# A change to a kernel

A Trainium2 kernel in raw Bass. Each change is traced through the code before it is run; then its result is given, and at the end why.

## The inputs

From the reference program:

~~~python
kernel_name = 'mk_seq_preln_d2_jaxref_r8_5ddeb3'
~~~

The reference program's inputs, by name, type and shape:

~~~text
L0_attn_hidden_states: float32 [2, 1024, 128]
L0_attn_q_w: float32 [128, 128]
L0_attn_k_w: float32 [128, 128]
L0_attn_v_w: float32 [128, 128]
L0_attn_b_w: float32 [128, 4]
L0_attn_qc_w: float32 [128, 1, 4]
L0_attn_kc_w: float32 [128, 1, 4]
L0_attn_vc_w: float32 [128, 1, 4]
L0_attn_fir_w1: float32 [128, 1, 1]
L0_attn_fir_w3: float32 [128, 1, 3]
L0_attn_fir_w7: float32 [128, 1, 7]
L0_attn_fir_w31: float32 [128, 1, 31]
L0_attn_mlp_w1: float32 [224, 128]
L0_attn_mlp_b1: float32 [128]
L0_attn_mlp_w2: float32 [128, 24]
L0_attn_mlp_b2: float32 [24]
L0_attn_gate_log_temp: float32 [4]
L0_attn_onorm_w: float32 [32]
L0_attn_o_w: float32 [128, 128]
L0_ffn_router_w: float32 [8, 128]
L0_ffn_router_b: float32 [8]
L0_ffn_gate_w: float32 [8, 512, 128]
L0_ffn_up_w: float32 [8, 512, 128]
L0_ffn_down_w: float32 [8, 128, 512]
L1_attn_Wq: float32 [128, 128]
L1_attn_bq: float32 [128]
L1_attn_Wk: float32 [128, 128]
L1_attn_bk: float32 [128]
L1_attn_Wv: float32 [128, 128]
L1_attn_bv: float32 [128]
L1_attn_Wo: float32 [128, 128]
L1_attn_bo: float32 [128]
L1_ffn_Wr: float32 [8, 128]
L1_ffn_W1: float32 [8, 128, 512]
L1_ffn_b1: float32 [8, 512]
L1_ffn_Wo: float32 [512, 128]
L1_ffn_bo: float32 [128]
L1_ffn_gamma: float32 [128]
L1_ffn_beta: float32 [128]
~~~

## The kernel

This version passes the check below. Parts that the changes do not touch are left out, as marked.

~~~python
import numpy as np
import concourse.bass as bass
import concourse.mybir as mybir
from concourse.alu_op_type import AluOpType as ALU
F32 = mybir.dt.float32
BF16 = mybir.dt.bfloat16
I32 = mybir.dt.int32
ACT = mybir.ActivationFunctionType
X = mybir.AxisListType.X
P = 128
B, L, D = 2, 1024, 128
T = B * L
NT = T // P
NTB = L // P
BLK = 512
NB = T // BLK
TPB = BLK // P
class Arena:
    def __init__(self, nc, words):
        self.t, self.words, self.top = nc.alloc_sbuf_tensor("arena", [P, words], F32), words, 0
# ... lines 21 to 41 left out
class Core:
    def __init__(self, nc):
        self.nc, self.mem, self.named = nc, {}, {}
        self.pe, self.dve, self.act, self.pool, self.sp = nc.tensor, nc.vector, nc.scalar, nc.gpsimd, nc.sync
# ... lines 46 to 62 left out
    def sb(self, name, shape, dtype=F32):
        self.mem[name] = self.arena.take(shape, dtype)
        return self.mem[name]
    def load(self, name, source, shape, dtype=F32):
        self.loads.on(self.sp.dma_start(self.sb(name, shape, dtype)[:], source), 16)
# ... lines 68 to 70 left out
def norm_dve(c, x, eps, landed):
# ... lines 72 to 84 left out
    for t in range(NT):
        dve.tensor_scalar(xn[:, t, :], x[:, t, :], mv[:, t, 0:1], rs[:, t:t + 1],
                          ALU.subtract, ALU.mult).then_inc(c.sem("n_row"), 1)
def norm_pe(c, banks):
    pe, ps, k, xn, ident = c.pe, c.psum, c.turn, c.mem["xn"], c.mem["ident"]
# ... lines 90 to 96 left out
def norm_act(c, banks, out_at):
    act, ps, k, rs = c.act, c.psum, c.turn, c.mem["rs"]
    act.wait_ge(c.sem("n_var"), k + 1)
    act.activation(rs[:], rs[:], ACT.Sqrt).then_inc(c.sem("n_root"), 1)
    for b in range(NB):
        act.wait_ge(c.sem("n_turned"), NB * k + b + 1)
        act.copy(out_at(b), ps[:, banks[b % len(banks)], :]).then_inc(c.sem("n_xnt"), 1)
# ... lines 104 to 110 left out
    pe, ps, xnT, lt, S = c.pe, c.psum, c.mem["xnT"], c.mem["lt"], c.sem
# ... lines 112 to 124 left out
    pe, ps, s, S = c.pe, c.psum, c.mem, c.sem
# ... lines 126 to 138 left out
def route_act(c, name):
    c.act.wait_ge(c.sem(name + "_gap"), 1)
    c.act.activation(c.mem["l2"][:], c.mem["l2"][:], ACT.Exp).then_inc(c.sem(name + "_gexp"), 1)
def route_dve(c, name, bias, top):
    s, dve, own, ps, S = c.mem, c.dve, c.own_dve, c.psum, c.sem
# ... lines 144 to 146 left out
    for k in range(top):
        dve.tensor_copy(s["values"][:, 0:2, k * NT:(k + 1) * NT], s["number"][:])
# ... lines 149 to 151 left out
    if bias is not None:
        dve_step(c, dve.tensor_tensor(lo[:], lg, bias[:].unsqueeze(1).broadcast_to([P, NT, NE]), ALU.add))
    else:
        dve_step(c, dve.tensor_copy(lo[:], lg))
    mine = lo[:].unsqueeze(3).broadcast_to([P, NT, NE, NE])
    other = lo[:].unsqueeze(2).broadcast_to([P, NT, NE, NE])
    dve.tensor_tensor(cmp[:], other, mine, ALU.is_gt)
    dve_step(c, dve.tensor_tensor(eq[:], other, mine, ALU.is_equal))
    lower = s["lower_b"][:].unsqueeze(1).broadcast_to([P, NT, NE * NE])
# ... lines 161 to 164 left out
    dve.tensor_scalar(sel[:], rank[:], float(top), None, ALU.is_lt).then_inc(S(name + "_chosen"), 1)
    dve.wait_ge(c.own_pool.sem, c.filled)
    before, total = ps[:, 3, 0:NT * NE], ps[:, 4, 0:NT * NE]
    masks = [first]
    own.on(dve.tensor_scalar(first[:], rank[:], 0.0, None, ALU.is_equal))
    if top == 2:
# ... lines 171 to 176 left out
        dve.tensor_tensor(l2[:], l2[:], l1[:], ALU.subtract).then_inc(S(name + "_gap"), 1)
# ... lines 178 to 185 left out
    count = a[:, 2 * NT, :].unsqueeze(2).broadcast_to([P, NE, NT])
    more, tiles, begin, end, below = (s[n] for n in ("more", "tiles", "begin", "end", "below"))
    dve_step(c, dve.tensor_tensor(more[:], count, s["mult"][:].unsqueeze(1).broadcast_to([P, NE, NT]), ALU.is_gt))
    dve_step(c, dve.tensor_reduce(tiles[:], more[:], X, ALU.add))
    dve_step(c, dve.tensor_tensor(below[:], s["lower"][:].rearrange("p (a b) -> p a b", b=NE),
                                  tiles[:].unsqueeze(1).broadcast_to([P, NE, NE]), ALU.mult))
    dve_step(c, dve.tensor_reduce(begin[:], below[:], X, ALU.add))
    own.on(dve.tensor_tensor(end[:], begin[:], tiles[:], ALU.add))
    dve_step(c, dve.tensor_scalar(begin[:], begin[:], float(P), None, ALU.mult))
    row, pick2, rowf, whole = (s[n] for n in ("row", "pick2", "rowf", "whole"))
    dve_step(c, dve.tensor_tensor(row[:], a[:, NT:2 * NT, :], begin[:].unsqueeze(1).broadcast_to([P, NT, NE]), ALU.add))
# ... lines 197 to 206 left out
    n, TC, values = tiles_of(top), top * NT, s["values"]
    flat = lambda v: v.rearrange("p k t -> p (k t)")
    if top == 2:
        dve.wait_ge(S(name + "_gexp"), 1)
        g, rest = s["g"], s["rest"]
        part = lambda c0: values[:, c0, :].rearrange("p (k t) -> p k t", k=top)
# ... lines 213 to 215 left out
        dve_step(c, dve.tensor_copy(part(2), g[:]))
        dve_step(c, dve.tensor_tensor(rest[:, 0], g[:], part(2), ALU.subtract))
        dve_step(c, dve.tensor_copy(part(3), rest[:, 0]))
        dve_step(c, dve.tensor_tensor(part(4), rest[:, 0], part(3), ALU.subtract))
    C = values.shape[1]
    at_lane, at_tile, carry = s["at_lane"], s["at_tile"], s["carry"]
    step = 2 * TPB
    for q in range(0, TC, step):
        r = slice(q, q + step)
        own.on(dve.tensor_tensor(at_lane[:, r, :], flat(s["lane_b"])[:, r].unsqueeze(2).broadcast_to([P, step, P]),
                                 s["lanes_b"][:].unsqueeze(1).broadcast_to([P, step, P]), ALU.is_equal))
        dve_step(c, dve.tensor_tensor(at_tile[:, r, :], flat(s["tile_b"])[:, r].unsqueeze(2).broadcast_to([P, step, n]),
                                      s["tiles_b"][:].unsqueeze(1).broadcast_to([P, step, n]), ALU.is_equal))
        dve.tensor_tensor(carry[:, r], at_tile[:, r, :].unsqueeze(2).broadcast_to([P, step, C, n]),
                          values[:, :, r].rearrange("p c k -> p k c").unsqueeze(3).broadcast_to([P, step, C, n]),
                          ALU.mult).then_inc(S(name + "_carry"), 1)
    after, owner, expert = s["after"], s["owner"], s["expert"]
    dve_step(c, dve.tensor_tensor(after[:], s["index"][:].unsqueeze(2).broadcast_to([1, n, NE]),
                                  end[0:1, :].unsqueeze(1).broadcast_to([1, n, NE]), ALU.is_ge))
    dve_step(c, dve.tensor_reduce(owner[:], after[:], X, ALU.add))
    dve.tensor_scalar(expert[:], owner[:], float(NE - 1), None, ALU.min).then_inc(S(name + "_owned"), 1)
# ... lines 237 to 267 left out
def experts_pe(c, name, top, gated):
    pe, ps, m, S = c.pe, c.psum, c.mem, c.sem
# ... lines 270 to 281 left out
    def step(turn, k):
# ... lines 283 to 290 left out
        if d.there:
            ed = bass.ds(expert_of(c, pe, d.t), 1) if gated else slice(0, 1)
# ... lines 293 to 311 left out
    dve, ps, m, S = c.dve, c.psum, c.mem, c.sem
# ... lines 313 to 356 left out
def experts_act(c, name, top, gated):
    act, ps, m, S = c.act, c.psum, c.mem, c.sem
# ... lines 359 to 361 left out
    def step(turn, k):
# ... lines 363 to 369 left out
        if g.there:
            act.wait_ge(hturned, g.t + 1)
            act.copy(ht[:], ps[:, 4, :]).then_inc(hcopied, 1)
    steps(act, n, step)
def experts_pool(c, name, top, gated, src, dst):
    pool, m, S = c.pool, c.mem, c.sem
# ... lines 376 to 379 left out
    add = dict(compute_op=ALU.add) if gated else {}
# ... lines 381 to 410 left out
def results_sp(c, name, top, rows):
    for k in range(SLOTS):
        c.sp.wait_ge(c.sem(f"{name}_stored{k}"), 16 * (tiles_of(top) // SLOTS))
    for n in range(NB):
        at = slice(n * TPB, (n + 1) * TPB)
        c.sp.dma_start(c.mem["e_back"][:, at, :],
                       rows[n * BLK:(n + 1) * BLK].rearrange("(t p) d -> p t d", p=P)).then_inc(c.sem(f"{name}_back{n}"), 16)
def sorted_memory(c, w, top, up):
# ... lines 419 to 425 left out
    c.load("index", w["index"][0:n].unsqueeze(0), [1, n])
    for name, shape in (("lo", [P, NT, NE]), ("rank", [P, NT, NE]),
# ... lines 428 to 436 left out
        c.sb(name, shape)
    c.sb("lt", [NE, NB, BLK])
    C = 5 if top == 2 else 2
    for name, shape in (("cmp", [P, NT, NE, NE]), ("eq", [P, NT, NE, NE]), ("lower_b", [P, NE * NE]), ("at_lane", [P, top * NT, P]), ("at_tile", [P, top * NT, n]), ("carry", [P, top * NT, C, n]),
                        ("values", [P, C, top * NT]), ("lanes_b", [P, P]), ("tiles_b", [P, n]), ("lane_b", [P, top, NT]),
                        ("tile_b", [P, top, NT])):
        c.sb(name, shape, BF16)
    for name, shape in (("rest", [P, 2, top, NT]), ("found", [P, C, n])):
        c.sb(name, shape)
    c.sb("source", [P, n], I32)
    c.sb("target", [P, n], I32)
    c.sb("whole", [P, 2, top, NT], I32)
    c.sb("e_from", [P, SLOTS], I32)
    c.sb("e_to", [P, SLOTS], I32)
    c.sb("expert", [1, n], I32)
# ... lines 452 to 455 left out
def ffn0_memory(c, w):
# ... lines 457 to 459 left out
    c.sb("e_down", [P, NE, F])
# ... lines 461 to 498 left out
def ffn1_memory(c, w):
# ... lines 500 to 503 left out
    c.sb("e_down", [P, 1, F])
    c.sb("f1_off", [P, NT])
    c.sb("e_bias", [P, NE, F])
def ffn1_sp(c, w, x, out):
    for name in ("up", "down", "bias"):
        source = w["f1_" + name]
        c.sp.dma_start(c.mem["e_" + name][:], source.partition_broadcast(P) if name == "bias" else source).then_inc(c.sem("f1_weights"), 16)
    c.weights = 48
    rows_out_sp(c, "f1", 1)
    results_sp(c, "f1", 1, c.rows_y[1])
    for n in range(NB):
        c.sp.wait_ge(c.sem("f1_done"), n + 1)
        c.sp.dma_start(block_of(out, n), x[:, n * TPB:(n + 1) * TPB, :]).then_inc(c.sem("out"), 16)
    c.sp.wait_ge(c.sem("out"), 16 * NB)
def ffn1_dve(c, x):
    m, dve, own, S = c.mem, c.dve, c.own_dve, c.sem
    bc = lambda v, k: m[v][:].unsqueeze(1).broadcast_to([P, k, D])
    norm_dve(c, x, 1e-5, None)
    dve.wait_ge(c.loads.sem, c.loads.n)
    logits_dve(c, "f1")
    route_dve(c, "f1", None, 1)
    y, bn, mv, rs, off, back = m["xn"], m["bn"], m["mv"], m["rs"], m["f1_off"], m["e_back"]
    dve.wait_ge(S("f1_rows"), 16)
    dve_step(c, dve.tensor_tensor(y[:], y[:], bc("f1_bo", NT), ALU.add))
    experts_dve(c, "f1", 1, False)
    dve_step(c, dve.tensor_tensor(x[:], x[:], bc("f1_beta", NT), ALU.add))
    for n in range(NB):
        dve.wait_ge(S(f"f1_back{n}"), 16)
        yb = y[:, n * TPB:(n + 1) * TPB, :]
        dve_step(c, dve.tensor_tensor(yb, yb, back[:, n * TPB:(n + 1) * TPB, :], ALU.add))
        for t in range(n * TPB, (n + 1) * TPB):
            own.on(dve.bn_stats(bn[:, t, :], y[:, t, :]))
        dve.wait_ge(own.sem, own.n)
        for t in range(n * TPB, (n + 1) * TPB):
            own.on(dve.bn_aggr(mv[:, t, :], bn[:, t, :]))
    dve.wait_ge(own.sem, own.n)
    dve.tensor_scalar(rs[:], mv[:, :, 1], 1e-12, None, ALU.add).then_inc(S("f1_var"), 1)
    dve.wait_ge(S("f1_root"), 1)
    dve_step(c, dve.reciprocal(rs[:], rs[:]))
    dve.scalar_tensor_tensor(off[:], mv[:, :, 0], -1.0, rs[:], ALU.mult, ALU.mult).then_inc(S("f1_off"), 1)
    for n in range(NB):
        at = slice(n * TPB, (n + 1) * TPB)
        dve.wait_ge(S("f1_scaled"), n + 1)
        dve_step(c, dve.tensor_tensor(back[:, at, :], back[:, at, :], bc("f1_gamma", TPB), ALU.mult))
        dve.tensor_tensor(x[:, at, :], x[:, at, :], back[:, at, :], ALU.add).then_inc(S("f1_done"), 1)
def ffn1_act(c):
    m, act, S = c.mem, c.act, c.sem
    y, back, rs, off = m["xn"], m["e_back"], m["rs"], m["f1_off"]
    norm_act(c, (6, 7), xnt_block(c))
    experts_act(c, "f1", 1, False)
    act.wait_ge(S("f1_var"), 1)
    act.activation(rs[:], rs[:], ACT.Sqrt).then_inc(S("f1_root"), 1)
    act.wait_ge(S("f1_off"), 1)
    for t in range(NT):
        z = act.activation(back[:, t, :], y[:, t, :], ACT.Identity, scale=rs[:, t:t + 1], bias=off[:, t:t + 1])
        if t % TPB == TPB - 1:
            z.then_inc(S("f1_scaled"), 1)
def ffn1_pe(c):
    norm_pe(c, (6, 7))
    c.pe.wait_ge(c.loads.sem, c.loads.n)
    logits_pe(c, "f1", c.mem["f1_rw"][:])
    route_pe(c, "f1", 1)
    experts_pe(c, "f1", 1, False)
def ffn1(c, w, x, out):
    ffn1_sp(c, w, x, out)
    ffn1_dve(c, x)
    ffn1_pe(c)
    ffn1_act(c)
    experts_pool(c, "f1", 1, False, c.rows_x[1], c.rows_y[1])
def ffn1_layout(a, out):
    out["f1_rw"] = a["L1_ffn_Wr"].T
    out["f1_up"] = a["L1_ffn_W1"].transpose(1, 0, 2)
    out["f1_bias"] = a["L1_ffn_b1"]
    out["f1_down"] = a["L1_ffn_Wo"].reshape(FC, P, D).transpose(1, 0, 2).reshape(P, 1, F)
    out["f1_bo"], out["f1_gamma"], out["f1_beta"] = a["L1_ffn_bo"], a["L1_ffn_gamma"], a["L1_ffn_beta"]
NH, HD = 16, 8
NG = 4
HG = NH // NG
PAIRS = 7
KR = PAIRS * HD
KA = KR + 3
S1B = 64
QH = L // BLK
U = 2 * NTB
G = B * NG
# ... lines 589 to 595 stand in the diff
    c.load("a1_bcol", w["a1_bcol"], [D, 4])
    c.load("a1_bv", w["a1_bv"].partition_broadcast(P), [P, D])
    c.load("a1_bo", w["a1_bo"].partition_broadcast(P), [P, D])
    c.load("a1_cos", w["a1_cos"], [D, L])
    c.load("a1_sin", w["a1_sin"], [D, L])
    c.sb("a1_part", [P, 4, 3, BLK], BF16)
    c.sb("a1_v", [P, NT, D])
# ... lines 603 to 609 stand in the diff
    c.sb("a1_mn", [P, 2, HG * 4])
    c.sb("a1_ms", [P, 3, 32], BF16)
    c.sb("a1_mt", [P, 3, 32], BF16)
    c.sb("a1_rd", [P, 2, NTB, HG])
# ... lines 614 to 620 stand in the diff
    pe, ps, m, S = c.pe, c.psum, c.mem, c.sem
    xnT, q, kk, va, pt, o = m["xnT"], m["a1_q"], m["a1_k"], m["a1_va"], m["a1_p"], m["a1_o"]
    norm_pe(c, (4, 5))
    pe.wait_ge(c.loads.sem, c.loads.n)
# ... lines 625 to 631 stand in the diff
        bank1, bank2 = banks_of(n)
        pe.matmul(ps[:, bank1, :], m[w1][:], xs, start=True, stop=True)
        pe.matmul(ps[:, bank2, :], m[w2][:], xs, start=True, stop=True).then_inc(S("a1_proj"), 1)
    def project_v(b):
        pe.wait_ge(S("n_xnt"), NB * c.turn + NB)
        for j in range(TPB):
            mm = pe.matmul(ps[:, 3 + b, j * D:(j + 1) * D], xnT[:, (b * TPB + j) * P:(b * TPB + j + 1) * P],
                           m["a1_wv"][:], start=True, stop=True)
        mm.then_inc(S("a1_vp"), 1)
    def max_half(n, half):
        g, qh, h, qt = tile_at(n)
# ... lines 643 to 650 stand in the diff
                pe.wait_ge(S(f"a1_one{g}"), 2 * 16)
            if n >= 2:
                pe.wait_ge(S("a1_red"), n - 1)
        rows = slice(S1B, S1B + KR)
        mm = pe.matmul(ps[:, bank + half, :], q[rows, k, h, (qh * 4 + qt) * P:(qh * 4 + qt + 1) * P],
                       kk[rows, k, h, half * BLK:(half + 1) * BLK], start=True, stop=True)
        if half == 1:
            mm.then_inc(S("a1_s1"), 1)
    def scores(u, h):
        st, qh, kb = u // U, u % U // NTB, u % NTB
        k, n = st % NG, u * HG + h
        if h == 0 and u % U == 0:
            pe.wait_ge(S(f"a1_two{st}"), 2 * 16)
        if h == 0 and kb == 0:
            pe.wait_ge(S(f"a1_mrow{qh}"), 16 * (st + 1))
        if n >= 3:
            pe.wait_ge(S("a1_exp"), n - 2)
        pe.matmul(ps[:, n % 3, :], kk[0:KA, k, h, kb * P:(kb + 1) * P],
                  q[0:KA, k, h, qh * BLK:(qh + 1) * BLK], start=True, stop=True).then_inc(S("a1_s2"), 1)
    def values(u):
        st, qh, kb = u // U, u % U // NTB, u % NTB
        if kb == 0:
            pe.wait_ge(S("a1_va"), st + 1)
            if u >= NTB:
                pe.wait_ge(S("a1_o"), u // NTB)
# ... lines 676 to 682 stand in the diff
        if n >= 2:
            pe.wait_ge(S("a1_at"), n - 1)
        pe.wait_ge(S("a1_red"), TILES)
        pe.wait_ge(S("a1_o"), QH * (n + 1))
        for j in range(NTB):
            mm = pe.transpose(ps[:, 3 + 2 * k + j // TPB, j % TPB * P:(j % TPB + 1) * P],
                              o[:, n * QH + j // TPB, j % TPB * P:(j % TPB + 1) * P], m["ident"][:])
# ... lines 690 to 709 stand in the diff
            scores(u, 2 * i)
            if n is not None:
                max_half(n, 0)
# ... lines 713 to 722 stand in the diff
        pe.wait_ge(S("a1_at"), (b // QH + 1) * NG)
        for j in range(TPB):
            mm = pe.transpose(ps[:, b % 3, j * P:(j + 1) * P], m["xn"][:, b * TPB + j, :], m["ident"][:])
        mm.then_inc(S("a1_att"), 1)
        if b == 2:
            pe.wait_ge(S("a1_ct"), 1)
    for b in range(NB):
        pe.wait_ge(S("a1_ct"), b + 1)
        for j in range(TPB):
            mm = pe.matmul(ps[:, 3 + b, j * D:(j + 1) * D], xnT[:, (b * TPB + j) * P:(b * TPB + j + 1) * P],
                           m["a1_wo"][:], start=True, stop=True)
# ... lines 734 to 740 stand in the diff
        what, b = UNITS1[n]
        lpos, b1, t = (b * BLK) % L, 2 * what, m["a1_t"][:, n]
        bank1, bank2 = banks_of(n)
        dve.wait_ge(S("a1_proj"), n + 1)
        own.on(dve.scalar_tensor_tensor(t[:, 0, :], ps[:, bank1, :], m["a1_bcol"][:, b1:b1 + 1],
                                        m["a1_cos"][:, lpos:lpos + BLK], ALU.add, ALU.mult))
        dve.scalar_tensor_tensor(t[:, 1, :], ps[:, bank2, :], m["a1_bcol"][:, b1 + 1:b1 + 2],
# ... lines 748 to 757 stand in the diff
        if n % 16 == 0 and e >= 2:
            dve.wait_ge(S("a1_mn"), e - 1)
        dve.wait_ge(S("a1_s1"), n + 1)
        dve.tensor_reduce(mx[:, qh, h * 4 + qt:h * 4 + qt + 1],
                          ps[:, bank:bank + 2, :].rearrange("p a b -> p (a b)"), X, ALU.max).then_inc(S("a1_red"), 1)
    def max_rows(e):
        dve.wait_ge(S("a1_split"), e + 1)
        if e:
            dve.wait_ge(S("a1_ms"), 64 * e)
# ... lines 767 to 783 stand in the diff
            max_rows((n - 19) // 16)
    max_rows(2 * G - 1)
    for n in range(G):
        b, g, k = n // NG, n % NG, n % 2
        dve.wait_ge(S("a1_ot"), n + 1)
        sums = ps[:, 3 + 2 * k:5 + 2 * k, :].rearrange("p a b -> p (a b)").rearrange("p (t h d) -> p t h d", t=NTB, d=32)
        dve_step(c, dve.reciprocal(m["a1_rd"][:, k], sums[:, :, :, HD]))
        dve.tensor_tensor(
            m["xn"][:, b * NTB:(b + 1) * NTB, g * 32:(g + 1) * 32].rearrange("p t (h d) -> p t h d", d=HD),
            sums[:, :, :, 0:HD], m["a1_rd"][:, k].unsqueeze(3).broadcast_to([P, NTB, HG, HD]),
            ALU.mult).then_inc(S("a1_at"), 1)
    dve.wait_ge(S("a1_biased"), 1)
    for b in range(NB):
        dve.wait_ge(S("a1_out"), b + 1)
        xb = x[:, b * TPB:(b + 1) * TPB, :]
        own.on(dve.tensor_tensor(xb, xb, ps[:, 3 + b, :].rearrange("p (t d) -> p t d", d=D), ALU.add))
def attn1_act(c):
    act, ps, m, S = c.act, c.psum, c.mem, c.sem
    pt, o = m["a1_p"], m["a1_o"]
    norm_act(c, (4, 5), xnt_block(c))
    act.wait_ge(c.loads.sem, c.loads.n)
    def leading(n):
        if n >= 4:
            act.wait_ge(S(f"a1_st{n - 4}"), 48)
# ... lines 808 to 857 stand in the diff
    for b in range(NB):
        act.wait_ge(S("a1_att"), b + 1)
        act.copy(m["xnT"][:, b * BLK:(b + 1) * BLK], ps[:, b % 3, :]).then_inc(S("a1_ct"), 1)
def pool_step(c, instruction):
    c.own_pool.on(instruction)
    c.pool.wait_ge(c.own_pool.sem, c.own_pool.n)
def attn1_pool(c, x):
    pool, own, m, S = c.pool, c.own_pool, c.mem, c.sem
    va, v, mx, mn, msp = m["a1_va"], m["a1_v"], m["a1_mx"], m["a1_mn"], m["a1_ms"]
    two = float(np.frombuffer(np.array([0x3F803F80], np.uint32).tobytes(), np.float32)[0])
    kwords = m["a1_k"][32:64].rearrange("p g h t -> p (g h t)").bitcast(F32)
    pool.memset(kwords, two).then_inc(S("a1_ones_k"), 1)
    pool.wait_ge(S("a1_ones_k"), 1)
    pool_step(c, pool.memset(va[:], 0.0))
    pool_step(c, pool.memset(va[:, :, :, HD:HD + 1], 1.0))
# ... lines 873 to 879 stand in the diff
        pool.wait_ge(S("a1_r1"), k + 1)
        pool.wait_ge(S("a1_h1"), n + 1)
        pool.tensor_tensor(part[:, 2, :], t[:, 1, :], part[:, 1, :], ALU.subtract).then_inc(S("a1_r2"), 1)
        pool.wait_ge(S("a1_r2"), k + 1)
    def rotate(n):
        what, b = UNITS1[n]
        lpos, t = (b * BLK) % L, m["a1_t"][:, n % 4]
        pool.wait_ge(S("a1_tt"), n + 1)
        pool_step(c, pool.tensor_tensor(t[:, 0, :], t[:, 0, :], m["a1_cos"][:, lpos:lpos + BLK], ALU.mult))
        pool_step(c, pool.tensor_tensor(t[:, 1, :], t[:, 1, :], m["a1_sin"][:, lpos:lpos + BLK], ALU.mult))
        pool.tensor_tensor(t[:, 0, :], t[:, 0, :], t[:, 1, :], ALU.add).then_inc(S("a1_r0"), 1)
        pool.wait_ge(S("a1_r0"), n + 1)
        subtract(n)
    def values(st):
# ... lines 894 to 901 stand in the diff
        pool.wait_ge(S("a1_red"), 16 * (e + 1))
        pool.tensor_scalar(mn[:, 0], mx[:, k, :], -1.0, None, ALU.mult).then_inc(S("a1_mn"), 1)
        pool.wait_ge(S("a1_mn"), e + 1)
        if e:
            pool.wait_ge(S("a1_mc"), e)
        pool_step(c, pool.tensor_copy(msp[:, 0, 0:16], mn[:, 0]))
        pool_step(c, pool.tensor_tensor(mn[:, 1], mn[:, 0], msp[:, 0, 0:16], ALU.subtract))
        pool_step(c, pool.tensor_copy(msp[:, 1, 0:16], mn[:, 1]))
# ... lines 910 to 921 stand in the diff
    rotate(7)
    split_rows(1)
    split_rows(2)
    pool.tensor_tensor(x[:], x[:], m["a1_bo"][:].unsqueeze(1).broadcast_to([P, NT, D]), ALU.add).then_inc(S("a1_biased"), 1)
    pool.wait_ge(S("a1_biased"), 1)
    for e in range(3, 2 * G):
        split_rows(e)
        if e >= 6 and e % 2 == 0 and e // 2 + 1 < G:
            values(e // 2 + 1)
def attn1_sp(c):
    nc, sp, m, S = c.nc, c.sp, c.mem, c.sem
    q, kk, mt = m["a1_q"], m["a1_k"], m["a1_mt"]
    scr = [nc.dram_tensor(f"scr_{n}", [NH, HD, PAIRS, T], BF16, kind="Internal").ap() for n in "qk"]
    scr_m = nc.dram_tensor("scr_m", [2, 3, HG * 4, 4, 32], BF16, kind="Internal").ap()
    def store(n):
        what, b = UNITS1[n]
        to = scr[what].rearrange("h d r t -> (h d) r t")[:, :, b * BLK:(b + 1) * BLK]
# ... lines 939 to 948 stand in the diff
        sp.dma_start((q, kk)[what][base:base + KR, k, :, to],
                     scr[what][k * HG:(k + 1) * HG, :, :, at].rearrange("h d r t -> (d r) h t")).then_inc(S(sem), 16)
    def group(base, g, name):
        k, b = g % NG, g // NG
        for what in (1, 0):
            load(what, base, k, slice(b * L, (b + 1) * L), slice(0, L), name)
    def max_rows(e):
        g, qh = e // 2, e % 2
        sp.wait_ge(S("a1_mc"), e + 1)
        for r in range(4):
            sp.dma_start(scr_m[qh, :, :, r, :].rearrange("a i j -> i a j"), mt[32 * r:32 * r + 16]).then_inc(S("a1_ms"), 16)
        sp.wait_ge(S("a1_ms"), 64 * (e + 1))
        sp.dma_start(q[KR:KA, g % NG, :, qh * BLK:(qh + 1) * BLK],
                     scr_m[qh].rearrange("a (h t) r j -> a h (t r j)", h=HG)).then_inc(S(f"a1_mrow{qh}"), 16)
# ... lines 963 to 972 stand in the diff
    load(0, S1B, 0, block[0], block[0], "a1_first")
    store(3)
    sp.wait_ge(S("a1_st3"), 48)
    load(0, S1B, 0, block[1], block[1], "a1_second")
    for g in range(NG):
        group(0, g, f"a1_two{g}")
        if g + 1 < NG:
            group(S1B, g + 1, f"a1_one{g + 1}")
        if g == 1:
            max_rows(0)
    for n in range(4, 6):
        store(n)
    max_rows(1)
    for n in range(6, 8):
        store(n)
    for n in range(4, 8):
        sp.wait_ge(S(f"a1_st{n}"), 48)
    max_rows(2)
    for e in range(3, 2 * G):
        max_rows(e)
        if e % 2 == 1 and e // 2 + 3 < G:
            g = e // 2 + 3
            sp.wait_ge(S("a1_s1"), 32 * (g - NG + 1))
            group(S1B, g, f"a1_one{g}")
            sp.wait_ge(S("a1_pv"), U * (g - NG + 1))
            group(0, g, f"a1_two{g}")
    for qh in range(2):
        sp.wait_ge(S(f"a1_mrow{qh}"), 16 * G)
def attn1(c, w, x):
    attn1_sp(c)
    attn1_pe(c)
    attn1_act(c)
    attn1_dve(c, x)
    attn1_pool(c, x)
def attn1_layout(a, out):
    swap = np.arange(D).reshape(-1, 2)[:, ::-1].reshape(-1)
    for n in ("q", "k"):
        out[f"a1_w{n}"] = a[f"L1_attn_W{n}"].T
        out[f"a1_w{n}s"] = a[f"L1_attn_W{n}"][swap].T
    out["a1_wv"] = a["L1_attn_Wv"].T
    out["a1_wo"] = a["L1_attn_Wo"].T
    bq, bk = a["L1_attn_bq"], a["L1_attn_bk"]
    out["a1_bcol"] = np.stack([bq, bq[swap], bk, bk[swap]], 1)
    out["a1_bv"], out["a1_bo"] = a["L1_attn_bv"], a["L1_attn_bo"]
    f = np.float32
    inv = (f(1.0) / f(10000.0) ** (np.arange(0, HD, 2, dtype=f) / f(HD))).astype(f)
    ang = np.repeat(np.arange(L, dtype=f)[:, None] * inv[None, :], 2, axis=1).T
    sign = np.where(np.arange(HD) % 2 == 0, f(-1), f(1))[:, None]
    out["a1_cos"] = np.tile(np.cos(ang), (NH, 1)).astype(f)
    out["a1_sin"] = np.tile(np.sin(ang) * sign, (NH, 1)).astype(f)
H0, DK = 4, 32
CH = 32
NCH = L // CH
S6 = 6
PAD = 32
GR = NCH // 4
QT, KTOK, AT, TT, VBTOK, KBTOK = range(6)
EYE, WT, OPS = 0, 1, 2
W_, SUO = 0, (1, 2)
BS, BU, BO = (slice(k * CH, (k + 1) * CH) for k in range(3))
FIRS = ((1, 0, 1), (2, 1, 2), (3, 3, 8))
UNITS = ((5,), (1, 2), (3, 0))
HEADS = [slice(32 * h, 32 * h + 32) for h in range(H0)]
def attn0_memory(c, w):
    for n, shape in (("w3", [D, 3, D]), ("bw", [D, D]), ("w1x", [D, D]), ("w1s", [P, D]), ("w2", [D, 24]),
                     ("b1", [D, 1]), ("tapc", [D, 2, 4]), ("ow", [D, D]), ("onorm", [D, 1]), ("fw1", [D, 1]), ("fw", [P, 44]),
                     ("heads", [P, P]), ("sel", [P, S6, 32]), ("strict", [P, CH]), ("incl", [P, CH]), ("diag", [P, CH])):
        c.load("a0_" + n, w["a0_" + n], shape)
    c.load("a0_b2", w["a0_b2"].partition_broadcast(P), [P, 24])
    c.load("a0_temp", w["a0_temp"].partition_broadcast(P), [P, H0])
    c.load("a0_eye", w["a0_eye"].partition_broadcast(P), [P, CH * CH])
    c.sb("a0_wf", [D, 4, D])
    c.sb("a0_wfir", [P, 44, 32])
    c.sb("a0_eps", [P, 2])
    c.sb("a0_tt", [P, 3, H0])
    c.sb("a0_lo", [P, NT, 24])
    c.sb("a0_m", [P, NT * H0])
    c.sb("a0_zero", [P, P])
    a, m = c.arena, c.mem
    begin = a.top
# ... lines 1053 to 1069 left out
    m["part"] = a.take([P, NB, BLK])
# ... lines 1071 to 1089 left out
def block_sl(n):
    return slice(n * BLK, (n + 1) * BLK)
# ... lines 1092 to 1094 left out
    sp, m, S = c.sp, c.mem, c.sem
# ... lines 1096 to 1116 left out
    pool, m, S = c.pool, c.mem, c.sem
# ... lines 1118 to 1140 left out
def attn0_dve(c, x):
    dve, own, ps, m, S = c.dve, c.own_dve, c.psum, c.mem, c.sem
# ... lines 1143 to 1151 left out
    dve.tensor_tensor(m["a0_wf"][:], m["a0_w3"][:, 0, :].unsqueeze(1).broadcast_to([D, 4, D]),
# ... lines 1153 to 1168 left out
    dve.tensor_tensor(m["a0_wfir"][:], m["a0_fw"][:].unsqueeze(2).broadcast_to([P, 44, 32]),
                      m["a0_diag"][:].unsqueeze(1).broadcast_to([P, 44, 32]), ALU.mult).then_inc(S("a0_wfir"), 1)
# ... lines 1171 to 1180 left out
    for b in range(B):
        for g in range(GR):
# ... lines 1183 to 1185 left out
            dve.tensor_tensor(am[:, b, 4 * g:4 * g + 4, :], prods[:, :, 1, :],
                              m["a0_strict"][:].unsqueeze(1).broadcast_to([P, 4, CH]), ALU.mult)
            dve.tensor_tensor(op[:, 4 * g:4 * g + 4, b, AT, :], prods[:, :, 0, :],
                              m["a0_incl"][:].unsqueeze(1).broadcast_to([P, 4, CH]), ALU.mult).then_inc(S("a0_am"), 1)
        ts = slice(b * L, (b + 1) * L)
# ... lines 1191 to 1193 left out
        if b == 0:
            eye = m["a0_eye"][:].rearrange("p (i j) -> p i j", i=CH).unsqueeze(1).broadcast_to([P, B, CH, CH])
# ... lines 1196 to 1200 left out
    for i in range(1, CH):
        dve_step(c, dve.tensor_tensor(prod[:, :, 0:i, 0:i], asub[:, :, 0:i, i].unsqueeze(2).broadcast_to([P, B, i, i]),
# ... lines 1203 to 1215 left out
    dve.tensor_copy(sbuf[:, :, :, EYE, :].rearrange("p k b i -> p (k b) i"),
                    m["a0_diag"][:].unsqueeze(1).broadcast_to([P, 2 * B, CH])).then_inc(S("a0_begun"), 1)
# ... lines 1218 to 1229 left out
    raw, stt, sqb, fu, part, tmp, lo, mh, wexp = (m[n] for n in ("raw", "stt", "sqb", "fu", "part", "tmp", "a0_lo", "a0_m", "wexp"))
    dve.wait_ge(S("a0_oc"), B * NCH)
    dve.wait_ge(S("a0_f1"), 1)
    for n in range(NB):
# ... lines 1234 to 1237 left out
        dve.tensor_tensor(full, ps[:, n, :], part[:, n, :], ALU.add).then_inc(S("a0_full"), 1)
# ... lines 1239 to 1242 left out
        dve_step(c, dve.tensor_tensor(stt[96:128, n, :], full[96:128], sqb[96:128, n % 2, :], ALU.subtract))
# ... lines 1244 to 1247 left out
    dve_step(c, dve.tensor_tensor(lo[:], ps[:, 0, 0:NT * 24].rearrange("p (t k) -> p t k", k=24),
                                  m["a0_b2"][:].unsqueeze(1).broadcast_to([P, NT, 24]), ALU.add))
    dve_step(c, dve.tensor_tensor(lo4, lo4, g2.unsqueeze(1).unsqueeze(3).broadcast_to([P, NT, H0, S6]), ALU.mult))
    dve_step(c, dve.tensor_reduce(mh[:], lo6, X, ALU.max))
    dve.tensor_tensor(lo6, lo6, mh[:].unsqueeze(2).broadcast_to([P, NT * H0, S6]), ALU.subtract).then_inc(S("a0_lm"), 1)
# ... lines 1253 to 1255 left out
    dve.tensor_tensor(lo6, lo6, mh[:].unsqueeze(2).broadcast_to([P, NT * H0, S6]), ALU.mult).then_inc(S("a0_wts"), 1)
    dve.wait_ge(S("a0_wts"), 1)
    for t in (1, 3):
        dve.tensor_copy(wexp[:, t].rearrange("p s (h d) -> p s h d", h=H0),
                        lo4[:, t].rearrange("p h s -> p s h").unsqueeze(3).broadcast_to([P, S6, H0, DK])).then_inc(S("a0_spread_d"), 1)
# ... lines 1261 to 1292 left out
def attn0_act(c):
    act, own, ps, m, S = c.act, c.own_act, c.psum, c.mem, c.sem
# ... lines 1295 to 1297 left out
    for n in range(NB):
        b, t0, sl, base = n // 2, n % 2 * BLK, block_sl(n), 4 * (n % 2)
        for s in (1, 2):
            act.wait_ge(S("a0_kv"), 2 * n + s)
            act.copy(z2[:, s - 1, b, 3 + t0:3 + t0 + BLK], ps[:, base + s, :]).then_inc(S("a0_z2"), 1)
# ... lines 1303 to 1305 left out
        act.activation(bt[:, sl], ps[:, base + 3, :], ACT.Tanh, scale=0.5)
# ... lines 1307 to 1320 left out
    for n in range(2 * NB):
        act.activation(ps[:, n, :], ps[:, n, :], ACT.Exp, scale=-0.5).then_inc(S("a0_rn"), 1)
    act.wait_ge(S("a0_qk"), 2 * NB)
    for n in range(B * GR):
        act.wait_ge(S("a0_ap"), n + 1)
        act.copy(kbuf[:, n % 2], kk[:, :, n * P:(n + 1) * P]).then_inc(S("a0_kbuf"), 1)
# ... lines 1327 to 1337 left out
    for n in range(NB + 1):
        for i, (s, _, _) in enumerate(FIRS):
# ... lines 1340 to 1346 left out
            if n < NB:
                act.wait_ge(S("a0_firm"), n * 3 + i + 1)
                act.copy(br[:, s, block_sl(n)], ps[:, 5 + (n * 3 + i) % 3, :]).then_inc(S("a0_fir"), 1)
        if n:
            act.wait_ge(S("a0_stat"), k)
            act.copy(m["part"][:, n - 1, :], ps[:, n - 1, :]).then_inc(S("a0_part"), 1)
    g0 = m["a0_tt"][:, 0, :]
    act.wait_ge(S("a0_g0"), 1)
    act.activation(g0, g0, ACT.Exp).then_inc(S("a0_softplus"), 1)
# ... lines 1356 to 1364 left out
    act.copy(sbuf[:, 0, :, OPS:8, :].rearrange("p b k i -> p b (k i)"), op[:, 0].rearrange("p b k i -> p b (k i)")).then_inc(S("a0_sb"), 1)
    negated(0, 0)
    with act.Fori(0, NCH // 2) as i:
        for par in range(2):
# ... lines 1369 to 1371 left out
            act.copy(sbuf[:, 1 - par, :, OPS:8, :].rearrange("p b k i -> p b (k i)"),
# ... lines 1373 to 1377 left out
    for n in range(NB):
# ... lines 1379 to 1383 left out
        act.activation(sqb[96:128, n % 2, :], raw[0:32, n % 2], ACT.Square, scale=float(DK) ** -0.5).then_inc(S("a0_msq"), 1)
# ... lines 1385 to 1390 left out
    act.activation(lo[:], lo[:], ACT.Exp).then_inc(S("a0_lexp"), 1)
    act.wait_ge(S("a0_wts"), 1)
    lo4 = lo[:].rearrange("p t (h s) -> p t h s", h=H0)
    for t in range(NT):
        if t not in (1, 3):
            act.copy(wexp[:, t].rearrange("p s (h d) -> p s h d", h=H0),
                     lo4[:, t].rearrange("p h s -> p s h").unsqueeze(3).broadcast_to([P, S6, H0, DK])).then_inc(S("a0_spread_a"), 1)
# ... lines 1398 to 1402 left out
    def logged(n):
        act.wait_ge(S("a0_ms"), n + 1)
        own.on(act.activation(ps[:, 4 + n, :], ps[:, 4 + n, :], ACT.Ln, bias=m["a0_eps"][:, 1:2], scale=1.0 / DK))
# ... lines 1406 to 1414 left out
    for n in range(NB):
        act.activation(ps[:, 4 + n, :], ps[:, 4 + n, :], ACT.Exp, scale=-0.5).then_inc(S("a0_rr"), 1)
def attn0_pe(c):
    pe, ps, m, S = c.pe, c.psum, c.mem, c.sem
# ... lines 1419 to 1439 left out
    for n in range(B * GR):
# ... lines 1441 to 1445 left out
        for cc in range(4):
            for hs in HEADS:
                cs = slice(cc * CH, (cc + 1) * CH)
                mm = pe.matmul(prods[hs, cc], kbuf[hs, par, 1, cs], kbuf[hs, par, 0:3:2, cs],
                               start=True, stop=True, skip_group_check=True)
        mm.then_inc(S("a0_ap"), 1)
    def statistics(k, s, n, start, stop):
        pe.wait_ge(S("a0_mom"), k + 1)
        for q, moving in enumerate((br[:, s, block_sl(n)], ab[:, k % 2, :], sq[:, k % 2, :], sq[:, k % 2, :])):
            mm = pe.matmul(ps[32 * q:32 * q + 32, n, :], m["a0_sel"][:, s, :], moving,
                           start=start, stop=stop, skip_group_check=True)
# ... lines 1457 to 1460 left out
    for n in range(NB + 1):
        b, t0 = n // 2, n % 2 * BLK
        for i, (_, g0, ng) in enumerate(FIRS):
            if n < NB:
                if n * 3 + i >= 3:
                    pe.wait_ge(S("a0_fir"), n * 3 + i - 2)
                for g in range(ng):
                    for h in range(H0):
                        mm = pe.matmul(ps[32 * h:32 * h + 32, 5 + (n * 3 + i) % 3, :], m["a0_wfir"][:, (g0 + g) * H0 + h, :],
                                       v4[:, h, b, PAD + t0 - 4 * g:PAD + t0 - 4 * g + BLK],
                                       start=g == 0, stop=g == ng - 1, skip_group_check=True)
# ... lines 1472 to 1476 left out
    def make_w(n, par, b):
# ... lines 1478 to 1480 left out
        for hs in HEADS:
            mm = pe.matmul(ps[hs, W_, b * CH:(b + 1) * CH], sbuf[hs, par, b, OPS + KBTOK, :], sbuf[hs, par, b, OPS + TT, :],
                           start=True, stop=True, skip_group_check=True)
        if b == B - 1:
            mm.then_inc(S("a0_w"), 1)
    def make_u(par, b):
        for hs in HEADS:
            pe.matmul(ps[hs, SUO[b], BU], sbuf[hs, par, b, OPS + VBTOK, :], sbuf[hs, par, b, OPS + TT, :],
                      start=True, stop=False, skip_group_check=True)
# ... lines 1490 to 1500 left out
    with pe.Fori(0, NCH // 2) as i:
        for par in range(2):
# ... lines 1503 to 1505 left out
            for b in range(B):
                pe.wait_ge(S("a0_sc"), n * B + b + 1)
                pe.sem_inc(S("unread"), 1)
                for hs in HEADS:
                    mm = pe.matmul(ps[hs, SUO[b], 0:3 * CH], st[hs, b, :], sbuf[hs, par, b, EYE:EYE + 3, :],
                                   start=False, stop=False, skip_group_check=True)
                mm.then_inc(S("a0_u"), 1)
            make_w(n + 1, 1 - par, 0)
            for b in range(B):
# ... lines 1515 to 1517 left out
                for hs in HEADS:
                    mm = pe.matmul(so[hs], uh[hs, b, :], sbuf[hs, par, b, OPS + KTOK:OPS + AT + 1, :],
                                   start=False, stop=True, skip_group_check=True)
# ... lines 1521 to 1629 left out
def common_memory(c, w):
# ... lines 1631 to 1639 left out
    c.act.dma_start(c.rows_y[0].rearrange("(k p) d -> p k d", p=P),
                    c.mem["zero"][:].unsqueeze(1).broadcast_to([P, NT + 1, D])).then_inc(c.sem("zeros"), 16)
# ... lines 1642 to 1681 left out
~~~

## The check

Each version is built for the chip and then run in the instruction-level simulator with its race detector on. The run must end, and the outputs must be finite and agree with the reference within bounds. A version can fail by a data race, a semaphore race, a deadlock, NaN or inf, wrong values, a read of memory that it has not written, or a refusal by the build. The simulator fills memory that was never written with NaN and refuses most reads of bytes that still belong to an earlier tile.

## Change 1, to the kernel above

~~~diff
--- before.py
+++ after.py
@@ -589,7 +589,7 @@
 TILES = 2 * U * G
 AHEAD = 26
 UNITS1 = ((1, 0), (1, 1), (0, 0), (0, 1), (1, 2), (1, 3), (0, 2), (0, 3))
-FAST = 4
+DVE_UNITS = (1, 2)
 def attn1_memory(c, w):
     for n in ("wq", "wqs", "wk", "wks", "wv", "wo"):
         c.load("a1_" + n, w["a1_" + n], [D, D])
@@ -603,7 +603,7 @@
     c.sb("a1_q", [P, NG, HG, L], BF16)
     c.sb("a1_k", [P, NG, HG, L], BF16)
     c.sb("a1_va", [P, NTB, NH, 32])
-    c.sb("a1_p", [P, 2 * HG, BLK])
+    c.sb("a1_p", [P, 3 * HG, BLK])
     c.sb("a1_o", [P, B * NG * QH, BLK])
     c.mem["a1_t"] = c.mem["a1_o"][:, 8:16, :].rearrange("p (n k) t -> p n k t", k=2)
     c.sb("a1_mx", [P, 2, HG * 4])
@@ -614,7 +614,7 @@
 def tile_at(n):
     return n // 32, n % 32 // 16, n % 16 // 4, n % 4
 def banks_of(n):
-    return ((0, 1), (2, 7))[n % 2]
+    return ((0, 1), (2, 7))[n % 2] if n < 6 else ((3, 4), (5, 6))[n % 2]
 def tiles_before(u):
     return [n for n in (2 * u + AHEAD, 2 * u + AHEAD + 1) if n < TILES]
 def attn1_pe(c):
@@ -625,7 +625,9 @@
     def project(n):
         what, b = UNITS1[n]
         pe.wait_ge(S("n_xnt"), NB * c.turn + b + 1)
-        if n >= 2:
+        if n >= 6:
+            pe.wait_ge(S("a1_v"), 2 * (n - 5))
+        elif n >= 2:
             pe.wait_ge(S("a1_tt"), n - 1)
         xs = xnT[:, b * BLK:(b + 1) * BLK]
         w1, w2 = (("a1_wq", "a1_wqs"), ("a1_wk", "a1_wks"))[what]
@@ -643,8 +645,10 @@
         k, bank = g % NG, 3 + 2 * (n % 2)
         if half == 0:
             if n == 0:
-                pe.wait_ge(S("a1_v"), NB)
+                pe.wait_ge(S("a1_tt"), 7)
                 pe.wait_ge(S("a1_first"), 3 * 16)
+            if n == 1:
+                pe.wait_ge(S("a1_tt"), 8)
             if n == 16:
                 pe.wait_ge(S("a1_second"), 16)
             if n >= 32 and n % 32 == 0:
@@ -676,7 +680,7 @@
         pe.wait_ge(S("a1_exp"), u * HG + HG)
         for h in range(HG):
             mm = pe.matmul(ps[32 * h:32 * h + 32, 7, :], va[:, kb, (st % NG) * HG + h, :],
-                           pt[:, (u % 2) * HG + h, :], start=kb == 0, stop=kb == NTB - 1, skip_group_check=True)
+                           pt[:, (u % 3) * HG + h, :], start=kb == 0, stop=kb == NTB - 1, skip_group_check=True)
         mm.then_inc(S("a1_pv"), 1)
     def out_turned(n):
         k = n % 2
@@ -690,20 +694,19 @@
         mm.then_inc(S("a1_ot"), 1)
     project(0)
     project(1)
-    for b in range(NB):
-        project_v(b)
     project(2)
+    project_v(0)
+    project_v(1)
     project(3)
+    project_v(2)
+    project_v(3)
     project(4)
     project(5)
+    project(6)
+    project(7)
     for n in range(AHEAD):
         max_half(n, 0)
         max_half(n, 1)
-        if n == 8:
-            project(6)
-        if n == 12:
-            project(7)
-    pe.wait_ge(S("a1_tt"), 8)
     for u in range(G * U):
         beside = tiles_before(u)
         for i, n in enumerate(beside or (None, None)):
@@ -713,10 +716,11 @@
             scores(u, 2 * i + 1)
             if n is not None:
                 max_half(n, 1)
-            if i == 0 and u:
-                values(u - 1)
+            if i == 0 and u >= 2:
+                values(u - 2)
         if not beside and u >= G * U - G + 1:
             out_turned(u - (G * U - G + 1))
+    values(G * U - 2)
     values(G * U - 1)
     out_turned(G - 1)
     for b in range(NB):
@@ -734,7 +738,7 @@
         mm.then_inc(S("a1_out"), 1)
 def attn1_dve(c, x):
     dve, own, ps, m, S = c.dve, c.own_dve, c.psum, c.mem, c.sem
-    v, mx, msp, mt, part = m["a1_v"], m["a1_mx"], m["a1_ms"], m["a1_mt"], m["a1_part"]
+    mx, msp, mt, part = m["a1_mx"], m["a1_ms"], m["a1_mt"], m["a1_part"]
     norm_dve(c, x, 1e-5, None)
     dve.wait_ge(c.loads.sem, c.loads.n)
     def project(n):
@@ -748,10 +752,13 @@
                                  m["a1_sin"][:, lpos:lpos + BLK], ALU.add, ALU.mult).then_inc(S("a1_tt"), 1)
         dve.wait_ge(S("a1_tt"), n + 1)
         dve.tensor_tensor(t[:, 0, :], t[:, 0, :], t[:, 1, :], ALU.add).then_inc(S("a1_r0"), 1)
-    def project_v(b):
-        dve.wait_ge(S("a1_vp"), b + 1)
-        dve.tensor_tensor(v[:, b * TPB:(b + 1) * TPB, :], ps[:, 3 + b, :].rearrange("p (t d) -> p t d", d=D),
-                          m["a1_bv"][:].unsqueeze(1).broadcast_to([P, TPB, D]), ALU.add).then_inc(S("a1_v"), 1)
+    def subtract(n, third):
+        t, p2 = m["a1_t"][:, n], part[:, n]
+        dve.wait_ge(S(("a1_h0", "a1_h1")[third - 1]), n + 1)
+        if third == 1:
+            dve.tensor_tensor(t[:, 1, :], t[:, 0, :], p2[:, 0, :], ALU.subtract).then_inc(S("a1_r1d"), 1)
+        else:
+            dve.tensor_tensor(p2[:, 2, :], t[:, 1, :], p2[:, 1, :], ALU.subtract).then_inc(S("a1_r2d"), 1)
     def max_tile(n):
         g, qh, h, qt = tile_at(n)
         bank, e = 3 + 2 * (n % 2), 2 * g + qh
@@ -767,17 +774,12 @@
         dve.transpose(mt[:].rearrange("p a b -> p (a b)"), msp[:].rearrange("p a b -> p (a b)")).then_inc(S("a1_mc"), 1)
     project(0)
     project(1)
-    project_v(0)
-    project_v(1)
     project(2)
-    t, p2 = m["a1_t"][:, 2], part[:, 2]
-    dve.wait_ge(S("a1_h0"), 3)
-    dve.tensor_tensor(t[:, 1, :], t[:, 0, :], p2[:, 0, :], ALU.subtract).then_inc(S("a1_r1q"), 1)
-    project_v(2)
-    dve.wait_ge(S("a1_h1"), 3)
-    dve.tensor_tensor(p2[:, 2, :], t[:, 1, :], p2[:, 1, :], ALU.subtract).then_inc(S("a1_r2q"), 1)
+    subtract(1, 1)
+    subtract(2, 1)
+    subtract(1, 2)
+    subtract(2, 2)
     project(3)
-    project_v(3)
     for n in range(TILES):
         max_tile(n)
         if n >= 19 and (n - 19) % 16 == 0:
@@ -808,50 +810,51 @@
         act.wait_ge(S("a1_r0"), n + 1)
         act.copy(m["a1_part"][:, n % 4, 0, :], m["a1_t"][:, n % 4, 0, :]).then_inc(S("a1_h0"), 1)
     def following(n):
-        if n == 2:
-            act.wait_ge(S("a1_r1q"), 1)
+        if n in DVE_UNITS:
+            act.wait_ge(S("a1_r1d"), n)
         else:
-            act.wait_ge(S("a1_r1"), n + 1 if n < 2 else n)
+            act.wait_ge(S("a1_r1"), 1 if n == 0 else n - 1)
         act.copy(m["a1_part"][:, n % 4, 1, :], m["a1_t"][:, n % 4, 1, :]).then_inc(S("a1_h1"), 1)
     def biased(n):
         what, b = UNITS1[n]
         act.wait_ge(S("a1_proj"), n + 1)
-        act.wait_ge(S("a1_r2"), n - 4 + 1 if n < 6 else n - 4)
-        if n == 6:
-            act.wait_ge(S("a1_r2q"), 1)
+        if n - 4 in DVE_UNITS:
+            act.wait_ge(S("a1_r2d"), n - 4)
+        else:
+            act.wait_ge(S("a1_r2"), 1 if n == 4 else n - 5)
         for k, bank in enumerate(banks_of(n)):
             z = act.activation(m["a1_t"][:, n % 4, k, :], ps[:, bank, :], ACT.Identity,
                                bias=m["a1_bcol"][:, 2 * what + k:2 * what + k + 1])
         z.then_inc(S("a1_tt"), 1)
+    def project_v(b):
+        act.wait_ge(S("a1_vp"), b + 1)
+        act.copy(m["a1_v"][:, b * TPB:(b + 1) * TPB, :], ps[:, 3 + b, :].rearrange("p (t d) -> p t d", d=D)).then_inc(S("a1_v"), 1)
     leading(0)
+    following(0)
     leading(1)
-    following(0)
     leading(2)
     following(1)
     following(2)
+    project_v(0)
+    project_v(1)
     leading(3)
+    project_v(2)
+    project_v(3)
     following(3)
-    biased(4)
-    biased(5)
-    leading(4)
-    following(4)
-    biased(6)
-    leading(5)
-    following(5)
-    biased(7)
-    leading(6)
-    following(6)
-    leading(7)
-    following(7)
+    for n in range(4, 8):
+        biased(n)
+    for n in range(4, 8):
+        leading(n)
+        following(n)
     for u in range(G * U):
         for h in range(HG):
             n = u * HG + h
             act.wait_ge(S("a1_s2"), n + 1)
-            if h == 0 and u >= 2:
-                act.wait_ge(S("a1_pv"), u - 1)
-            act.activation(pt[:, (u % 2) * HG + h, :], ps[:, n % 3, :], ACT.Exp, scale=float(HD) ** -0.5).then_inc(S("a1_exp"), 1)
-        if u and u % NTB == 0:
-            act.wait_ge(S("a1_pv"), u)
+            if h == 0 and u >= 3:
+                act.wait_ge(S("a1_pv"), u - 2)
+            act.activation(pt[:, (u % 3) * HG + h, :], ps[:, n % 3, :], ACT.Exp, scale=float(HD) ** -0.5).then_inc(S("a1_exp"), 1)
+        if u > 1 and u % NTB == 1:
+            act.wait_ge(S("a1_pv"), u - 1)
             act.copy(o[:, u // NTB - 1, :], ps[:, 7, :]).then_inc(S("a1_o"), 1)
     act.wait_ge(S("a1_pv"), G * U)
     act.copy(o[:, G * QH - 1, :], ps[:, 7, :]).then_inc(S("a1_o"), 1)
@@ -873,7 +876,7 @@
     pool_step(c, pool.memset(msp[:], 0.0))
     pool.wait_ge(c.loads.sem, c.loads.n)
     def subtract(n):
-        k = n if n < 2 else n - 1
+        k = 0 if n == 0 else n - 2
         t, part = m["a1_t"][:, n % 4], m["a1_part"][:, n % 4]
         pool.wait_ge(S("a1_h0"), n + 1)
         pool.tensor_tensor(t[:, 1, :], t[:, 0, :], part[:, 0, :], ALU.subtract).then_inc(S("a1_r1"), 1)
@@ -894,8 +897,11 @@
         k, b = st % NG, st // NG
         if st >= NG:
             pool.wait_ge(S("a1_pv"), (st - NG + 1) * U)
-        pool.tensor_copy(va[:, :, k * HG:(k + 1) * HG, 0:HD],
-                         v[:, b * NTB:(b + 1) * NTB, k * HG * HD:(k + 1) * HG * HD].rearrange("p t (h d) -> p t h d", d=HD)).then_inc(S("a1_va"), 1)
+        at = slice(k * HG * HD, (k + 1) * HG * HD)
+        pool.tensor_tensor(va[:, :, k * HG:(k + 1) * HG, 0:HD],
+                           v[:, b * NTB:(b + 1) * NTB, at].rearrange("p t (h d) -> p t h d", d=HD),
+                           m["a1_bv"][:, at].rearrange("p (h d) -> p h d", d=HD).unsqueeze(1).broadcast_to([P, NTB, HG, HD]),
+                           ALU.add).then_inc(S("a1_va"), 1)
         pool.wait_ge(S("a1_va"), st + 1)
     def split_rows(e):
         k = e % 2
@@ -910,12 +916,11 @@
         pool.tensor_tensor(msp[:, 2, 0:16], mn[:, 1], msp[:, 1, 0:16], ALU.subtract).then_inc(S("a1_split"), 1)
         pool.wait_ge(S("a1_split"), e + 1)
     subtract(0)
-    subtract(1)
     subtract(3)
+    rotate(4)
     pool.wait_ge(S("a1_v"), NB)
     for st in range(NG):
         values(st)
-    rotate(4)
     rotate(5)
     rotate(6)
     split_rows(0)
@@ -939,10 +944,10 @@
         for third in range(3):
             if third < 2:
                 sp.wait_ge(S(("a1_h0", "a1_h1")[third]), n + 1)
-            elif n == 2:
-                sp.wait_ge(S("a1_r2q"), 1)
+            elif n in DVE_UNITS:
+                sp.wait_ge(S("a1_r2d"), n)
             else:
-                sp.wait_ge(S("a1_r2"), n + 1 if n < 2 else n)
+                sp.wait_ge(S("a1_r2"), 1 if n == 0 else n - 1)
             rows = to[:, 3 * third:min(3 * third + 3, PAIRS), :] if what == 0 else to[:, third:PAIRS:3, :]
             sp.dma_start(rows, m["a1_part"][:, n % 4, third, :].unsqueeze(1).broadcast_to([P, rows.shape[1], BLK])).then_inc(S(f"a1_st{n}"), 16)
     def load(what, base, k, at, to, sem):
@@ -963,10 +968,10 @@
     block = [slice(b * BLK, (b + 1) * BLK) for b in range(QH)]
     store(0)
     store(1)
+    store(2)
     sp.wait_ge(S("a1_ones_k"), 1)
     sp.wait_ge(S("a1_st0"), 48)
     load(1, S1B, 0, block[0], block[0], "a1_first")
-    store(2)
     sp.wait_ge(S("a1_st1"), 48)
     load(1, S1B, 0, block[1], block[1], "a1_first")
     sp.wait_ge(S("a1_st2"), 48)
~~~

### Trace

1. The diff, in order:
   - `FAST` is dropped and `DVE_UNITS = (1, 2)` is added.
   - `a1_p` grows from 8 to 12 rows of 512 fp32.
   - `banks_of` sends units 6 and 7 to banks (3,4) and (5,6).
   - PE `project` waits on `a1_v` for n >= 6.
   - `max_half` waits for `a1_tt` 7 and 8.
   - PE `values` uses `u % 3`, PE order changes, and values lag by two.
   - On DVE, `project_v` goes and `subtract(n, third)` comes with `a1_r1d` and `a1_r2d`.
   - ACT gets new r1/r2 counts, `project_v`, a new order, and new `a1_pv` waits around exp and the `o` copy.
   - Pool changes `k`, adds `a1_bv` inside `values`, and moves `rotate(4)`.
   - SP changes its r2 counts and moves `store(2)`.

2. Space. `a1_p` goes from 16384 to 24576 bytes a partition. The visible attn1 buffers are:
   - weights, columns and tables 12304, part 12288, v 8192
   - q and k 65536, va 16384, p 24576, o 32768, small ones about 900

   Together they come to about 172944 bytes. The shared buffers are partly in left-out lines; x, xn and xnT would be about 24600 more, about 197.5 thousand against about 212,800. The arena size is not printed, so the full total cannot be formed. No printed line shows an overflow.

3. PSUM banks of the projections. Units 0, 2 and 4 use (0,1), and units 1, 3 and 5 use (2,7). `project(2)` waits tt >= 1, `project(3)` tt >= 2, `project(4)` tt >= 3 and `project(5)` tt >= 4, each the reader of the same pair. V blocks use banks 3, 4, 5, 6. `norm_pe` used banks 4 and 5, and `project_v` waits for all NB `n_xnt` copies. `project(6)` on (3,4) waits `a1_v` >= 2, which is ACT's copies of banks 3 and 4. `project(7)` on (5,6) waits >= 4. Each overwrite follows its reader.

4. Does tile 0 overwrite banks 3 and 4 while ACT reads unit 6? `pe.wait_ge(S("a1_tt"), 7)` follows `biased(6)`. Tile 1 takes banks 5 and 6 after tt >= 8. The removed tt >= 8 wait before scores is met inside tile 1, so banks 0 to 2 and 7 are free as well.

5. Is `a1_tt` ordered between its two engines? DVE makes 1 to 4. ACT's `biased(4)` follows `following(3)`, which waits r1 >= 2. That is Pool's `subtract(3)`, after h0 >= 4, after r0 >= 4, after DVE's own wait for tt >= 4. The increments cannot mix. `a1_r0` is ordered the same way: `rotate(4)` waits tt >= 5.

6. Counts of r1 and r2. Pool subtracts units 0, 3, 4, 5, 6, 7, giving totals 1, 2, 3, 4, 5, 6. The formula `1 if n == 0 else n - 1` gives 2 for unit 3 and 6 for unit 7. Pool's k is 0 for unit 0, and 1 for unit 3, waiting for k + 1 = 2. DVE gives r1d 1 for unit 1 and 2 for unit 2, and r2d likewise. `biased(4)` waits r2 >= 1, `biased(5)` r2d >= 1, `biased(6)` r2d >= 2, and `biased(7)` r2 >= 2. All agree with the units they name.

7. Same-engine dependency in DVE `subtract`. The Trainium skill's VectorE page says DRAIN does not make a read after write safe. Third 2 reads `t[:, 1]` that third 1 wrote. It waits h1 >= n + 1, and `following(n)` waits r1d >= n, so the write is complete. Third 1 reads `t[:, 0]` after h0, hence after r0, and its overwrite of `t[:, 1]` follows the add that read it. Both links pass through ACT and close.

8. Start-up order and deadlock.
   - ACT runs leading 0 (r0 1), following 0 (Pool r1 1), leading 1 and 2 (DVE projects 0 to 2), then following 1 and 2 (DVE r1d).
   - DVE then gets h1 2 and 3 and reaches `project(3)`; PE needed only tt >= 2 for it.
   - ACT copies V blocks 0 and 1, leads 3, copies 2 and 3, and follows 3 through Pool.
   - `biased(4)` to `biased(7)` need proj 5 to 8, of which PE needs tt 4 and `a1_v` 4, both already made.
   - Pool sits in `rotate(4)` for h0 >= 5, given by `leading(4)` after r0 >= 5 and `a1_st0` >= 48. SP's `store(0)` needs h0, h1 and r2 of unit 0 only.
   - `leading(5)` waits r0 >= 6, from `rotate(5)`, which runs after `values(0..3)`, and these need only `a1_v` 4.

   No cycle.

9. Does ACT wait for something behind `split_rows(0)`? `following(7)` needs `rotate(7)`, which comes after `split_rows(0)`, which needs red >= 16. PE tiles 0 to 15 need the first loads. SP's loads need st0, st1 and st2, and `store(2)` ends on r2d 2. None needs an exp. `leading(7)` waits st3, and SP stores 3 before `max_rows(0)`. It closes.

10. `part` reuse: `leading(n)` for n >= 4 waits 48 on `a1_st{n-4}`, covering all three DMAs of the slot, the DVE-written third included. `biased` overwrites `a1_t` slot n % 4 after the matching r2, and r2 itself followed h0 and h1.

11. Three `a1_p` slots. At u = 3 ACT overwrites slot 0 and waits pv >= 1, that is values(0). At u = 50 it waits 48, that is values(47), and 47 % 3 = 50 % 3 = 2. At u = 127 it waits 125, values(124), and both are 1 modulo 3. PE issues values(u-3) in step u-1, ahead of need, and `values(u)` waits exp >= 4u + 4 and reads `u % 3`.

12. Bank 7 and the `o` copy. ACT copies at u = 9, 17, ..., 121, index u//8 - 1 = 0 to 14. At u = 9 it waits pv >= 8; values(7) is issued in PE step 9. values(8) falls in step 10 and waits `a1_o` >= 1, made after exp 40, while scores(10, 0) and (10, 1) wait only for exp 38 and 39. Last: values(120) in step 122 waits `a1_o` >= 15, made at u = 121 after values(119) of step 121. `out_turned(0)` comes after that and needs only 2. After the loop values(126) and values(127) give pv 128, the copy to index 15 gives `a1_o` 16, and `out_turned(7)` passes. Indices 8 to 15 alias `a1_t`; index 8 is first written at u = 73, after every `following`.

13. Longer lag against other pv waits. Pool `values(4)` waits pv >= 16, values(15) in step 17. It stands after `split_rows(6)`, which needs tile 111, near step 42. SP at e = 3 waits pv >= 16 after mc 4, which needs tile 67, near step 20. Neither holds the progress of PE.

14. V bias. `a1_v` is now raw, written by ACT. Pool waits `c.loads` and `a1_v` >= 4 first. Shapes: va and v [P, 8, 4, 8], bv [P, 32] to [P, 4, 8], broadcast to [P, 8, 4, 8], with the same column slice `at`. All in SBUF, so legal for Pool. Each value gets its bias once, and the ones column at HD is not touched.

15. Names: DVE no longer uses `v`; `part` is still bound. No printed line uses `FAST` any more; uses in the left-out lines cannot be checked.

16. Forecast: no fault emerges. The riskiest new access is bank 7's restart by values(8) beside ACT's later copy, closed by `pe.wait_ge(S("a1_o"), u // NTB)` and ACT's `a1_pv` >= u - 1. The remaining doubt is the 8 KiB growth against an unprinted arena size. The version should pass.

Verdict before the run: it passes the check (chance of passing: 88 in 100).

### Result

The version passed the check. It also gave the right result on a Trainium2 chip.

## Why change 1 passed

A near version deadlocked:

~~~text
DeadlockException: Deadlock detected!
simulate(): machine quiescent with 33 timeline(s) still parked — deadlock:
  core 0 I-4412: parked on SemWait { wait: SyncWait { sync_type: semaphore, id: 225, ant_name: Some("a1_r2d"), wait_mode: sem_ge_imm, wait_value: Some(1), wait_reg: None }, receive_overhead_ns: 0 }
  core 0 I-4677: parked on SemWait { wait: SyncWait { sync_type: semaphore, id: 112, ant_name: Some("a1_tt"), wait_mode: sem_ge_imm, wait_value: Some(4), wait_reg: None }, receive_overhead_ns: 29 }
[cut]
~~~

From that version to this one:

~~~diff
--- before.py
+++ after.py
@@ -755,5 +755,5 @@
     def subtract(n, third):
         t, p2 = m["a1_t"][:, n], part[:, n]
-        dve.wait_ge(S(("a1_h0", "a1_h1")[third - 1]), (3, 2)[third - 1] if n == 1 else (4, 3)[third - 1])
+        dve.wait_ge(S(("a1_h0", "a1_h1")[third - 1]), n + 1)
         if third == 1:
             dve.tensor_tensor(t[:, 1, :], t[:, 0, :], p2[:, 0, :], ALU.subtract).then_inc(S("a1_r1d"), 1)
~~~

The easy place to break is the DVE start-up order: `subtract(1, 1)`, `subtract(2, 1)`, `subtract(1, 2)` and `subtract(2, 2)` all stand before `project(3)`. Here `dve.wait_ge(S(("a1_h0", "a1_h1")[third - 1]), n + 1)` asks for h0 2 and 3, then h1 2 and 3. Those come from `leading(1)`, `leading(2)`, `following(1)` and `following(2)`, none of which needs `project(3)`.

The near version asks `a1_h0` >= 4 in `subtract(2, 1)` (and >= 3 in `subtract(1, 1)`). Increment 4 is made by `leading(3)`, which waits `a1_r0` >= 4, made only by DVE's `project(3)` behind the blocked wait. ACT is held even earlier: `following(2)` waits `a1_r1d` >= 2, which that same `subtract(2, 1)` would make.

The message names two of the parked waits, neither of them the cycle itself. `a1_r2d` >= 1 is likely SP in `store(1)`, since DVE never reaches `subtract(1, 2)`. `a1_tt` >= 4 is likely PE in `project(5)`, through `pe.wait_ge(S("a1_tt"), n - 1)`.

The rule comes from the code: an in-order queue must not wait on a count whose producer needs an instruction behind that wait. The unit's own count n + 1 suffices, because it is the copy of that unit.

The trace in hindsight. The forecast was right. Step 8 decided it by walking the start-up queues, with "DVE then gets h1 2 and 3 and reaches `project(3)`"; steps 6 and 7 supplied the counts.

Step 12 is false in "`out_turned(0)` comes after that": G * U - G + 1 is 121, so `out_turned(0)` runs in step 121, before `values(120)` in step 122. Of `a1_o` it needs only 2, so nothing changes.

Steps 2 and 15 rested partly on left-out lines, the arena size and uses of `FAST`; the passing run settles that the build accepts both.

To carry over. When start-up work is moved to another in-order engine, check for each wait that the count it asks for can be made without any instruction behind it on the same queue.
